# A change to a kernel

A Trainium2 kernel in raw Bass. Each change is traced through the code before it is run; then its result is given, and at the end why.

## The inputs

From the reference program:

~~~python
kernel_name = 'mk_xattn_seq_d2_seqx_r4_2b42ea'
~~~

The reference program's inputs, by name, type and shape:

~~~text
x: float32 [16, 256, 512]
ctx_2048: float32 [16, 256, 512]
mask_BxS2_bf1: bool [16, 256]
L0_xattn_ln1_w: float32 [512]
L0_xattn_ln1_b: float32 [512]
L0_xattn_ln2_w: float32 [512]
L0_xattn_ln2_b: float32 [512]
L0_xattn_maa_x: float32 [512]
L0_xattn_maa_w1: float32 [512, 160]
L0_xattn_maa_w2: float32 [5, 32, 512]
L0_xattn_maa_stack: float32 [5, 512]
L0_xattn_time_decay: float32 [512]
L0_xattn_decay_w1: float32 [512, 64]
L0_xattn_decay_w2: float32 [64, 512]
L0_xattn_faaaa: float32 [32, 16]
L0_xattn_Wr: float32 [512, 512]
L0_xattn_Wk: float32 [512, 512]
L0_xattn_Wv: float32 [512, 512]
L0_xattn_Wg: float32 [512, 512]
L0_xattn_Wo: float32 [512, 512]
L0_xattn_gn_w: float32 [512]
L0_xattn_gn_b: float32 [512]
L0_xattn_ffn_maa_k: float32 [512]
L0_xattn_ffn_maa_r: float32 [512]
L0_xattn_ffn_Wk: float32 [512, 512]
L0_xattn_ffn_Wr: float32 [512, 512]
L0_xattn_ffn_Wv: float32 [512, 512]
L1_xattn_ln1_w: float32 [512]
L1_xattn_ln1_b: float32 [512]
L1_xattn_q_w: float32 [512, 512]
L1_xattn_q_b: float32 [512]
L1_xattn_k_w: float32 [512, 512]
L1_xattn_k_b: float32 [512]
L1_xattn_v_w: float32 [512, 512]
L1_xattn_v_b: float32 [512]
L1_xattn_cproj_w: float32 [512, 512]
L1_xattn_cproj_b: float32 [512]
L1_xattn_ln2_w: float32 [512]
L1_xattn_ln2_b: float32 [512]
L1_xattn_fc_w: float32 [512, 2048]
L1_xattn_fc_b: float32 [2048]
L1_xattn_proj_w: float32 [2048, 512]
L1_xattn_proj_b: float32 [512]
~~~

## The kernel

This version passes the check below. Parts that the changes do not touch are left out, as marked.

~~~python
from contextlib import ExitStack
import concourse.bass as bass
from concourse import mybir
F32 = mybir.dt.float32
F32R = mybir.dt.float32r
U8 = mybir.dt.uint8
ALU = mybir.AluOpType
ACT = mybir.ActivationFunctionType
B, T, E = 16, 256, 512
EC = E // 128
TJ = T // 128
S = 16
# ... lines 13 to 20 left out
VA = ["ln1_w", "ln1_b", "maa_x", "maa_k", "maa_w", "maa_v", "maa_r", "maa_g", "time_decay", "bonus",
      "gn_w", "gn_b", "ln2_w", "ln2_b", "ffn_maa_k", "ffn_maa_r"]
VB = ["ln1_w", "ln1_b", "q_b", "k_b"]
VM = ["ln2_w", "ln2_b"]
QKVO = (1, 0, 2, 3)
def alone(eng, sem):
    eng.sem_inc(sem, 1)
class Steps:
    def __init__(self, sem, names):
        self.sem, self.names, self.per = sem, names, len(names)
    def count(self, b, name):
        return b * self.per + self.names.index(name) + 1
def later(b):
    return not isinstance(b, int) or b > 0
def build(nc, x, prev1, prev2, s0, ctxt, mask, vec_a, w_a, maa1, maa2, maa2b, dec1, dec2,
          vec_b, vec_m, w_b, fc_b, rows_b, ident, blocks, sel_in, sel_out, scratch, scratch2, out):
    ctx = ExitStack()
    with ctx:
        def sem(name):
            return ctx.enter_context(nc.semaphore(name))
# ... lines 41 to 44 left out
        W = sb(ctx, "W", [128, 6, EC, E])
# ... lines 46 to 100 left out
        xn2 = sb(ca, "xn2", [128, EC, T + 1])
        sx2 = xl[:, :, :].rearrange("p j (a t) -> p (j a) t", a=2)
        xk = sb(ca, "xk", [128, EC, T])
        xr = sb(ca, "xr", [128, EC, T])
        kk = sb(ca, "kk", [128, EC, T])
        tr = xk[:, :, :].rearrange("p (j a) t -> p j (a t)", a=2)
        def vcol(name, c):
            return va[:, VA.index(name), c:c + 1]
# ... lines 109 to 117 left out
        saved = sem("saved")
        halves = ["a", "b"]
        cs = range(EC)
        X_PE = steps("X_PE", ["turn_a", "turn_b", "hid"] + [f"mix{g}{h}" for g in range(NG) for h in halves])
        X_ACT = steps("X_ACT", [f"xn{c}" for c in cs] + ["h1", "h2"])
        X_DVE = steps("X_DVE", ["stat", "mean", "norm", "prev", "shift"] + [f"xx{c}" for c in cs]
                      + [f"mix{g}{c}" for g in range(NG) for c in cs])
        X_POOL = steps("X_POOL", ["eps", "rstd"] + [f"x5{g}{h}" for g in range(NG) for h in halves])
        P_PE = steps("P_PE", ["dh"] + [f"{n}{c}" for c in cs for n in ("zk", "vr")])
        P_ACT = steps("P_ACT", ["dh"] + [f"{n}{c}" for c in cs for n in ("ez", "w", "k", "v", "vhi", "r")])
        P_DVE = steps("P_DVE", [f"vlo{c}" for c in cs])
# ... lines 129 to 134 left out
        elements = [(c, e) for c in cs for e in range(NE)]
# ... lines 136 to 142 left out
        S_POOL = steps("S_POOL", [n for c in cs for q in qs for n in (f"s0{c}{q}", f"rs{c}{q}")])
        S_ACT = steps("S_ACT", [n for c in cs for n in (f"att{c}", f"sq{c}")])
        N_PE = steps("N_PE", [f"var{h}" for h in halves])
        N_ACT = steps("N_ACT", [f"sd{h}" for h in halves])
        N_DVE = steps("N_DVE", [f"{n}{c}" for c in cs for n in ("rstd", "norm", "affine", "gate")])
        K_PE = steps("K_PE", ["wo0", "wo1", "turn_a", "turn_b"] + [f"fk{h}" for h in halves]
                     + ["fr0", "fr1", "fv0", "fv1"])
        K_ACT = steps("K_ACT", [f"xn{c}" for c in cs] + [f"{n}{h}" for h in halves for n in ("relu", "kk")]
                      + ["th0", "th1"])
        K_DVE = steps("K_DVE", ["x10", "x11", "stat", "mean", "norm", "prev", "shift", "xk", "xr"]
# ... lines 153 to 168 left out
        def sp_x1(sp, b):
            if later(b):
                sp.wait_ge(K_DVE.sem, K_DVE.count(b - 1, "out1"))
            sp.dma_start(x1[:, :, :], x[b].rearrange("(j p) e -> p j e", p=128)).then_inc(x1_in, 16)
            sp.dma_start(pr2[:, :], prev2[b]).then_inc(x1_in, 16)
        def sp_save(sp, b):
            sp.wait_ge(K_DVE.sem, K_DVE.count(b, "out1"))
            sp.dma_start(scratch[b].rearrange("(j p) e -> p j e", p=128), tr[:, :, :]).then_inc(saved, 16)
# ... lines 177 to 190 left out
        def x_pe_hid(pe, b):
            pe.wait_ge(X_DVE.sem, X_DVE.count(b, "xx3"))
            pe.wait_ge(X_ACT.sem, X_ACT.count(b, "xn1"))
            for m, (o, n) in enumerate(((0, 128), (T, MAA))):
                for c in cs:
# ... lines 196 to 209 left out
        def x_act1(act, b):
            if later(b):
                act.wait_ge(X_DVE.sem, X_DVE.count(b - 1, "shift"))
            if later(b):
                act.wait_ge(X_POOL.sem, X_POOL.count(b - 1, f"x5{NG - 1}b"))
            for c in cs:
                act.wait_ge(X_PE.sem, X_PE.count(b, "turn_a" if c < 2 else "turn_b"))
                act.activation(xn[:, c, 1:T + 1], XB[c // 2][:, (c % 2) * T:(c % 2 + 1) * T], ACT.Identity,
                               bias=vcol("ln1_b", c), scale=vcol("ln1_w", c)).then_inc(X_ACT.sem, 1)
# ... lines 219 to 238 left out
        def x_dve_norm(dve, b):
            dve.wait_ge(X_POOL.sem, X_POOL.count(b, "rstd"))
            dve.wait_ge(X_DVE.sem, X_DVE.count(b, "mean"))
            for j in range(TJ):
                last = dve.tensor_scalar(x_t[:, j, :], x_t[:, j, :], mv[:, j, 0:1], rstd[:, j:j + 1],
                                         ALU.subtract, ALU.mult)
            last.then_inc(X_DVE.sem, 1)
        def x_dve_shift(dve, b):
# ... lines 247 to 251 left out
            dve.tensor_tensor(sx[:, :, :], xn[:, :, 0:T], xn[:, :, 1:T + 1], ALU.subtract).then_inc(X_DVE.sem, 1)
        def x_dve_xx(dve, b):
            dve.wait_ge(X_DVE.sem, X_DVE.count(b, "shift"))
            if later(b):
                dve.wait_ge(P_PE.sem, P_PE.count(b - 1, f"zk{EC - 1}"))
            for c in cs:
                dve.scalar_tensor_tensor(xx[:, c, :], sx[:, c, :], vcol("maa_x", c), xn[:, c, 1:T + 1],
                                         ALU.mult, ALU.add).then_inc(X_DVE.sem, 1)
        def x_dve2(dve, b, g):
# ... lines 261 to 266 left out
            for c in cs:
                if c % 2 == 0:
                    dve.wait_ge(X_PE.sem, X_PE.count(b, f"mix{g}{halves[c // 2]}"))
                dve.scalar_tensor_tensor(x5[:, g, c, :], XB[c // 2][:, (c % 2) * T:(c % 2 + 1) * T],
                                         va[:, VA.index("maa_k") + g, c:c + 1], sx[:, c, :],
                                         ALU.add, ALU.mult).then_inc(X_DVE.sem, 1)
        def x_pool1(pool, b):
# ... lines 274 to 279 left out
            pool.tensor_scalar(ve[:, :], mv[:, :, 1], 1.0, EPS, ALU.mult, ALU.add).then_inc(X_POOL.sem, 1)
            pool.wait_ge(X_POOL.sem, X_POOL.count(b, "eps"))
            pool.tensor_tensor(rstd[:, :], ve[:, :], mhalf[:, :], ALU.pow).then_inc(X_POOL.sem, 1)
        def x_pool2(pool, b, g):
            for h in range(2):
                pool.wait_ge(X_DVE.sem, X_DVE.count(b, f"mix{g}{2 * h + 1}"))
                pool.tensor_tensor(x5[:, g, 2 * h:2 * h + 2, :], x5[:, g, 2 * h:2 * h + 2, :],
                                   xn[:, 2 * h:2 * h + 2, 1:T + 1], ALU.add).then_inc(X_POOL.sem, 1)
        def project(pe, bank, half, wt, g, c):
            for i in cs:
                last = pe.matmul(bank[:, half * T:(half + 1) * T], W[:, wt, i, c * 128:(c + 1) * 128],
                                 x5[:, g, i, :], start=(i == 0), stop=(i == EC - 1))
            return last
        def p_pe(pe, b, c):
            if c == 0:
# ... lines 295 to 297 left out
                for i in cs:
# ... lines 299 to 318 left out
        def p_act(act, b, c):
# ... lines 320 to 332 left out
            act.activation(ez[:, :], PB[0][:, T:2 * T], ACT.Exp, bias=vcol("time_decay", c)).then_inc(P_ACT.sem, 1)
            act.wait_ge(P_ACT.sem, P_ACT.count(b, f"ez{c}"))
            act.activation(w_[:, c, :], ez[:, :], ACT.Exp, scale=-1.0).then_inc(P_ACT.sem, 1)
            act.activation(k_[:, c, :], PB[0][:, 0:T], ACT.Copy).then_inc(P_ACT.sem, 1)
        def p_act_vr(act, b, c, u):
# ... lines 338 to 342 left out
            act.activation(v_[:, c, :], PB[1][:, 0:T], ACT.Copy).then_inc(P_ACT.sem, 1)
# ... lines 344 to 347 left out
            act.activation(vhi[:, c, :], PB[1][:, 0:T], ACT.Copy).then_inc(P_ACT.sem, 1)
            if later(b):
                act.wait_ge(S_POOL.sem, S_POOL.count(b - 1, f"rs{c}{S // 2 - 1}"))
            act.activation(r_[:, c, :], PB[1][:, T:2 * T], ACT.Copy).then_inc(P_ACT.sem, 1)
        def p_dve(dve, b, c, u):
# ... lines 353 to 357 left out
            dve.tensor_tensor(vlo[:, c, :], v_[:, c, :], vhi[:, c, :].bitcast(F32), ALU.subtract)\
# ... lines 359 to 378 left out
        def g_dve(dve, b, h):
# ... lines 380 to 382 left out
            dve.scalar_tensor_tensor(g2[:, 2 * h:2 * h + 2, :], th[:, :, :], 1.0,
                                     PB[h][:, :].rearrange("p (c t) -> p c t", c=2), ALU.add, ALU.mult)\
# ... lines 385 to 387 left out
        def s_values(pe, b, c, e):
# ... lines 389 to 397 left out
            else:
                for n in range(2):
                    for part, v in enumerate((vhi, vlo)):
                        last = pe.matmul(value_bank(c, e)[:, n * T:(n + 1) * T], seli[:, 2 * e + n, :], v[:, c, :],
                                         start=(part == 0), stop=(part == 1))
# ... lines 403 to 425 left out
        def s_dve(dve, b, c, e):
# ... lines 427 to 432 left out
            if e == BONUS:
# ... lines 434 to 438 left out
                dve.tensor_tensor(zv[:, :], value_bank(c, e)[:, 0:T], v_[:, c, :], ALU.mult).then_inc(S_DVE.sem, 1)
# ... lines 440 to 442 left out
            elif c:
                dve.wait_ge(S_DVE.sem, S_DVE.count(b, f"scan{c - 1}{BONUS - 2 + e}"))
            dve.tensor_tensor(kv[:, e % 2], value_bank(c, e)[:, :].rearrange("p (e t) -> p e t", e=2),
                              k_[:, c, :].unsqueeze(1).broadcast_to([128, 2, T]), ALU.mult)\
# ... lines 447 to 450 left out
            elif c:
# ... lines 452 to 455 left out
            for n in range(2):
                d = 2 * e + n
                last = dve.tensor_tensor_scan(st[:, e % 2, n, 1:T + 1], w_[:, c, :], kv[:, e % 2, n, :],
                                              s0t[:, c, d:d + 1], ALU.mult, ALU.add)
            last.then_inc(S_DVE.sem, 1)
            if e == 1:
# ... lines 462 to 466 left out
                dve.scalar_tensor_tensor(ru[:, :], r_[:, c, :], vcol("bonus", c), k_[:, c, :], ALU.mult, ALU.mult)\
                   .then_inc(S_DVE.sem, 1)
        def s_pool(pool, b, c, q):
# ... lines 470 to 476 left out
            elif c:
# ... lines 478 to 487 left out
            elif c:
# ... lines 489 to 492 left out
            pool.tensor_tensor(rs[:, q % 2], st[:, q % 2, :, 0:T],
                               r_[:, c, :].unsqueeze(1).broadcast_to([128, 2, T]), ALU.mult)\
                .then_inc(S_POOL.sem, 1)
        def s_act(act, b, c, e):
# ... lines 497 to 504 left out
            act.activation(att[:, c, :], AB[:, 0:T], ACT.Copy).then_inc(S_ACT.sem, 1)
            act.activation(sq[:, c, :], AB[:, 0:T], ACT.Square).then_inc(S_ACT.sem, 1)
        def n_pe(pe, b, h):
            if later(b):
                if h:
                    pe.wait_ge(K_DVE.sem, K_DVE.count(b - 1, "rv1"))
# ... lines 511 to 524 left out
        def n_dve(dve, b, c):
# ... lines 526 to 528 left out
            dve.tensor_tensor(att[:, c, :], att[:, c, :], sq[:, c, :], ALU.mult).then_inc(N_DVE.sem, 1)
            dve.wait_ge(N_DVE.sem, N_DVE.count(b, f"norm{c}"))
            dve.tensor_scalar(att[:, c, :], att[:, c, :], half_gn[:, 0, c:c + 1], half_gn[:, 1, c:c + 1],
                              ALU.mult, ALU.add).then_inc(N_DVE.sem, 1)
            dve.wait_ge(N_DVE.sem, N_DVE.count(b, f"affine{c}"))
            dve.wait_ge(G_DVE.sem, G_DVE.count(b, "gb"))
            dve.tensor_tensor(att[:, c, :], att[:, c, :], g2[:, c, :], ALU.mult).then_inc(N_DVE.sem, 1)
        def k_pe_wo(pe, b, j, u):
            if u == 0:
                if j:
                    pe.wait_ge(K_DVE.sem, K_DVE.count(b, "x10"))
# ... lines 540 to 542 left out
            for c in (2 * u, 2 * u + 1):
                last = pe.matmul(KB[:, :], att[:, c, j * 128:(j + 1) * 128], W[:, WO, c, :],
# ... lines 545 to 547 left out
        def k_pe2(pe, b, h):
            if h:
                pe.wait_ge(K_ACT.sem, K_ACT.count(b, "xn1"))
            else:
                pe.wait_ge(K_DVE.sem, K_DVE.count(b, "norm"))
# ... lines 553 to 557 left out
        def k_pe_fk(pe, b, h, u):
            if u == 0:
                if h:
                    pe.wait_ge(K_ACT.sem, K_ACT.count(b, "relua"))
                else:
                    pe.wait_ge(K_DVE.sem, K_DVE.count(b, "xk"))
                    pe.wait_ge(K_ACT.sem, K_ACT.count(b, "xn3"))
            c = 2 * h + u
            for i in cs:
                last = pe.matmul(KB[:, u * T:(u + 1) * T], W[:, FWK, i, c * 128:(c + 1) * 128],
                                 xk[:, i, :], start=(i == 0), stop=(i == EC - 1))
            if u:
                last.then_inc(K_PE.sem, 1)
        def k_pe_fr(pe, b, j, u):
            if u == 0:
                if j == 0:
                    pe.wait_ge(K_DVE.sem, K_DVE.count(b, "xr"))
                pe.wait_ge(K_ACT.sem, K_ACT.count(b, "relub" if j == 0 else "th0"))
            for c in (2 * u, 2 * u + 1):
                last = pe.matmul(KB[:, :], xr[:, c, j * 128:(j + 1) * 128], Wf[:, 0, c, :],
# ... lines 578 to 580 left out
        def k_pe_fv(pe, b, j, u):
            if u == 0:
                if j:
                    pe.wait_ge(K_DVE.sem, K_DVE.count(b, "rv0"))
                else:
                    pe.wait_ge(K_ACT.sem, K_ACT.count(b, "th1"))
                    if not isinstance(b, int) or b < B - 1:
# ... lines 588 to 593 left out
        def k_act1(act, b, h):
            if h == 0:
                if later(b):
                    act.wait_ge(K_DVE.sem, K_DVE.count(b - 1, "xr"))
            act.wait_ge(K_PE.sem, K_PE.count(b, f"turn_{halves[h]}"))
            for c in (2 * h, 2 * h + 1):
                act.activation(xn2[:, c, 1:T + 1], KB[:, (c % 2) * T:(c % 2 + 1) * T], ACT.Identity,
                               bias=vcol("ln2_b", c), scale=vcol("ln2_w", c)).then_inc(K_ACT.sem, 1)
        def k_act_fk(act, b, h, u):
# ... lines 603 to 608 left out
            act.wait_ge(K_PE.sem, K_PE.count(b, f"fk{halves[h]}"))
# ... lines 610 to 612 left out
        def k_act_fr(act, b, j, u):
            if u == 0:
                return
            act.wait_ge(K_PE.sem, K_PE.count(b, f"fr{j}"))
            act.activation(tr[:, j, :], KB[:, :], ACT.Tanh, scale=0.5).then_inc(K_ACT.sem, 1)
        def k_dve_wo(dve, b, j, u):
# ... lines 619 to 622 left out
            dve.wait_ge(K_PE.sem, K_PE.count(b, f"wo{j}"))
            dve.tensor_tensor(x1[:, j, :], x1[:, j, :], KB[:, :], ALU.add).then_inc(K_DVE.sem, 1)
        def k_dve_stat(dve, b):
            dve.wait_ge(K_DVE.sem, K_DVE.count(b, "x11"))
            for j in range(TJ):
                last = dve.bn_stats(stat2[:, j, :], x1[:, j, :])
            last.then_inc(K_DVE.sem, 1)
            dve.wait_ge(K_DVE.sem, K_DVE.count(b, "stat"))
# ... lines 631 to 633 left out
            last.then_inc(K_DVE.sem, 1)
        def k_dve_norm(dve, b):
            dve.wait_ge(K_DVE.sem, K_DVE.count(b, "mean"))
            dve.wait_ge(K_POOL.sem, K_POOL.count(b, "rstd"))
            for j in range(TJ):
                last = dve.tensor_scalar(xl[:, j, :], x1[:, j, :], mv2[:, j, 0:1], rstd2[:, j:j + 1],
                                         ALU.subtract, ALU.mult)
            last.then_inc(K_DVE.sem, 1)
        def k_dve2(dve, b):
            dve.tensor_copy(xn2[:, :, 0], pr2[:, :]).then_inc(K_DVE.sem, 1)
# ... lines 644 to 659 stand in the diff
            dve.wait_ge(K_ACT.sem, K_ACT.count(b, f"th{j}"))
            dve.wait_ge(K_PE.sem, K_PE.count(b, f"fv{j}"))
            dve.scalar_tensor_tensor(tr[:, j, :], tr[:, j, :], 1.0, KB[:, :], ALU.add, ALU.mult)\
               .then_inc(K_DVE.sem, 1)
            dve.wait_ge(K_DVE.sem, K_DVE.count(b, f"rv{j}"))
            dve.scalar_tensor_tensor(tr[:, j, :], tr[:, j, :], 0.5, x1[:, j, :], ALU.mult, ALU.add)\
               .then_inc(K_DVE.sem, 1)
        def k_pool(pool, b):
            if later(b):
                pool.wait_ge(K_DVE.sem, K_DVE.count(b - 1, "norm"))
            pool.wait_ge(K_DVE.sem, K_DVE.count(b, "mean"))
            alone(pool, passed)
            pool.tensor_scalar(ve2[:, :], mv2[:, :, 1], 1.0, EPS, ALU.mult, ALU.add).then_inc(K_POOL.sem, 1)
            pool.wait_ge(K_POOL.sem, K_POOL.count(b, "eps"))
            pool.tensor_tensor(rstd2[:, :], ve2[:, :], mhalf[:, :], ALU.pow).then_inc(K_POOL.sem, 1)
        LAG = 2
        SLOTS = {
            -1: [("G", 0, 0, 0), ("N_out", -1, 2)], 0: [("G", 0, 0, 1), ("N_out", -1, 3)], 1: [("G", 0, 1, 0)],
# ... lines 678 to 687 stand in the diff
            35: [("fv", -1, 1, 1)],
        }
        TAIL = [("P_zk", 1, 3), ("X_xx", 2), ("P_vr", 1, 3, 0), ("P_vr", 1, 3, 1), ("N", 0, 1), ("S_begin", 1),
                ("X_hid", 2), ("save", -1)]
        def round_a(eng, p, i, lag):
            def do(name, ahead, *more):
                b = i + ahead
                if name in p and (not isinstance(b, int) or 0 <= b < B):
                    p[name](eng, b, *more)
            do("s0", 0)
            do("x", 2)
            do("x1", -1)
            for slot in range(-1, len(elements) + lag):
                if 0 <= slot < len(elements):
                    do("S", 0, *elements[slot])
                for name, ahead, *more in SLOTS.get(slot - lag, ()):
                    do(name, ahead, *more)
            for name, ahead, *more in TAIL:
                do(name, ahead, *more)
        def phase_a(eng, p, lag=0):
            def do(name, b, *more):
                if name in p:
                    p[name](eng, b, *more)
            for b in range(2):
                do("x", b)
                do("loads", b)
                for name in ("X_stat", "X_norm", "X_turn", "X_shift"):
                    do(name, b)
                if b:
                    do("proj_in", 0)
                    for c in cs:
                        do("P_zk", 0, c)
                        do("P_vr", 0, c, 0)
                        do("P_vr", 0, c, 1)
# ... lines 722 to 725 left out
                else:
                    for g in range(NG):
                        do("X_mix", 0, g)
            do("weights_in", 0)
            round_a(eng, p, 0, lag)
            round_a(eng, p, 1, lag)
            with eng.Fori(2, B - 2) as i:
                round_a(eng, p, i, lag)
            round_a(eng, p, B - 2, lag)
            round_a(eng, p, B - 1, lag)
            do("x1", B - 1)
# ... lines 737 to 743 stand in the diff
                    do(name, B - 1, *more, 1)
                    continue
                do(name, B - 1, *more)
        a_done = [X_PE, X_ACT, X_DVE, X_POOL, P_PE, P_ACT, P_DVE, G_PE, G_ACT, G_DVE, S_PE, S_DVE, S_POOL,
                  S_ACT, N_PE, N_ACT, N_DVE, K_PE, K_ACT, K_DVE, K_POOL]
        def end_a(eng):
            for s in a_done:
                eng.wait_ge(s.sem, B * s.per)
            eng.wait_ge(saved, 16 * B)
        ca.close()
        cb = ctx.enter_context(ExitStack())
        WQH = sb(cb, "WQH", [128, 4, EC, E], F32R)
        WQL = sb(cb, "WQL", [128, 4, EC, E], F32R)
# ... lines 757 to 785 left out
        b_in1 = sem("b_in1")
# ... lines 787 to 792 left out
        split_hi = sem("split_hi")
        split_lo = sem("split_lo")
        hs = range(AH)
        L_PE = steps("L_PE", ["turn_a", "turn_b", "k_a", "q_a", "k_b", "q_b"])
        L_ACT = steps("L_ACT", ["cxh"] + [f"{n}{c}" for c in cs for n in ("hn", "hnh")]
# ... lines 798 to 815 left out
        def bcol(name, c):
            return vb[:, VB.index(name), c:c + 1]
        def thirds(pe, dst, high, low, moving_high, moving_low, start, stop):
            pe.matmul(dst, high, moving_high, start=start, stop=False)
            pe.matmul(dst, high, moving_low, start=False, stop=False)
            return pe.matmul(dst, low, moving_high, start=False, stop=stop)
# ... lines 822 to 827 left out
        def l_pe(pe, b):
# ... lines 829 to 837 left out
        def l_pe_qk(pe, b, slot, c):
# ... lines 839 to 841 left out
            elif c == 2:
                pe.wait_ge(L_ACT.sem, L_ACT.count(b, f"{'qk'[slot]}1"))
            for i in cs:
                wc = slice(c * 128, (c + 1) * 128)
                last = thirds(pe, LB[slot][:, (c % 2) * T:(c % 2 + 1) * T], WQH[:, slot, i, wc], WQL[:, slot, i, wc],
# ... lines 847 to 849 left out
        def l_pe_v(pe, b, j, half):
            if half == 0:
                pe.wait_ge(L_ACT.sem, L_ACT.count(b, f"{'qk'[j]}3"))
            for c in (2 * half, 2 * half + 1):
                tok = slice(j * 128, (j + 1) * 128)
                last = thirds(pe, LB[j][:, :], cxh[:, c, tok], cxl[:, c, tok], WQH[:, 2, c, :], WQL[:, 2, c, :],
                              c == 0, c == EC - 1)
            if half:
                last.then_inc(V_PE.sem, 1)
        def l_act(act, b):
# ... lines 860 to 862 left out
            act.activation(cxh[:, :, :], cx[:, :, :], ACT.Copy).then_inc(L_ACT.sem, 1)
        def l_act_turn(act, b):
# ... lines 865 to 868 left out
            for c in cs:
                act.wait_ge(L_PE.sem, L_PE.count(b, f"turn_{halves[c // 2]}"))
                for dst in (hn[:, c, :], hnh[:, c, :]):
                    act.activation(dst, LB[c // 2][:, (c % 2) * T:(c % 2 + 1) * T], ACT.Identity,
                                   bias=bcol("ln1_b", c), scale=bcol("ln1_w", c)).then_inc(L_ACT.sem, 1)
        def l_act_qk(act, b, slot, h):
# ... lines 875 to 894 left out
        def l_dve_norm(dve, b):
            dve.wait_ge(L_DVE.sem, L_DVE.count(b, "mean"))
            dve.wait_ge(L_POOL.sem, L_POOL.count(b, "rstd"))
            for j in range(TJ):
                last = dve.tensor_scalar(h_in[:, j, :], h_in[:, j, :], bmv[:, j, 0:1], brstd[:, j:j + 1],
                                         ALU.subtract, ALU.mult)
            last.then_inc(L_DVE.sem, 1)
        def l_dve_low_cx(dve, b):
# ... lines 903 to 905 left out
            dve.tensor_tensor(cxl[:, :, :], cx[:, :, :], cxh[:, :, :].bitcast(F32), ALU.subtract)\
               .then_inc(L_DVE.sem, 1)
        def l_dve_low(dve, b):
# ... lines 909 to 911 left out
            dve.tensor_tensor(hnl[:, :, :], hn[:, :, :], hnh[:, :, :].bitcast(F32), ALU.subtract)\
               .then_inc(L_DVE.sem, 1)
        def l_dve_mask(dve, b):
            if later(b):
                dve.wait_ge(A_DVE.sem, A_DVE.count(b - 1, f"m{AH - 1}"))
            dve.tensor_scalar(mneg[:, :], mk8[:, :], 0.0, MASKED, ALU.is_equal, ALU.mult).then_inc(L_DVE.sem, 1)
        def l_dve_v(dve, b, j, half):
            if half == 0:
# ... lines 920 to 924 left out
            dve.tensor_tensor(vt[:, j, :], LB[j][:, :], rows[:, 0, :], ALU.add).then_inc(V_DVE.sem, 1)
        def l_pool(pool, b):
# ... lines 927 to 930 left out
            pool.tensor_scalar(bve[:, :], bmv[:, :, 1], 1.0, EPS, ALU.mult, ALU.add).then_inc(L_POOL.sem, 1)
# ... lines 932 to 935 left out
        def a_pe(pe, b, h):
# ... lines 937 to 979 left out
        def a_dve(dve, b, h):
            if h < AH:
# ... lines 982 to 990 left out
                for j in range(TJ):
                    last = dve.tensor_tensor_reduce(out=sc[:, h % NSC, j, :], in0=SB[h % 2][:, j * T:(j + 1) * T],
                                                    in1=mneg[:, :], scale=1.0, scalar=MASKED, op0=ALU.add, op1=ALU.max,
# ... lines 994 to 998 left out
                dve.tensor_scalar(nmx[:, h % 2, :], mx[:, h % 2, :], -SCALE, None, ALU.mult).then_inc(A_DVE.sem, 1)
            if 1 <= h <= AH:
# ... lines 1001 to 1004 left out
                for j in range(TJ):
                    last = dve.tensor_scalar(sc[:, n % NSC, j, :], sc[:, n % NSC, j, :], rden[:, n % 2, j:j + 1], None,
                                             ALU.mult)
                last.then_inc(A_DVE.sem, 1)
        def a_act(act, b, h):
            if 0 <= h - TURN < AH:
                n = h - TURN
                act.wait_ge(A_PE.sem, A_PE.count(b, f"t{n}"))
                act.activation(pt[:, n % 2], TBK[:, :].rearrange("p (i t) -> p i t", i=2), ACT.Copy).then_inc(A_ACT.sem, 1)
# ... lines 1014 to 1026 left out
        def c_pe_out(pe, b, j, half):
            if half == 0:
# ... lines 1029 to 1032 left out
            for c in (2 * half, 2 * half + 1):
                tok = slice(j * 128, (j + 1) * 128)
                last = thirds(pe, CB[:, :], aoh[:, c, tok], aol[:, c, tok], WQH[:, 3, c, :], WQL[:, 3, c, :],
                              c == 0, c == EC - 1)
            if half:
                last.then_inc(C_PE.sem, 1)
        def c_dve_low(dve, b, h):
# ... lines 1040 to 1042 left out
            half = slice(2 * h, 2 * h + 2)
            dve.tensor_tensor(aol[:, half, :], aot[:, half, :], aoh[:, half, :].bitcast(F32), ALU.subtract)\
               .then_inc(C_DVE.sem, 1)
        def c_dve_hid(dve, b, j, half):
            if half == 0:
# ... lines 1048 to 1051 left out
            dve.tensor_tensor(hb[:, j, :], CB[:, :], hb[:, j, :], ALU.add).then_inc(C_DVE.sem, 1)
        def c_act(act, b, h):
# ... lines 1054 to 1058 left out
            for dst in (aot[:, 2 * h:2 * h + 2, :], aoh[:, 2 * h:2 * h + 2, :]):
                act.activation(dst, OB[h][:, :].rearrange("p (c t) -> p c t", c=2), ACT.Copy).then_inc(C_ACT.sem, 1)
        def c_pool(pool, b):
            pool.wait_ge(hb_in, 16 * b + 16)
            pool.tensor_tensor(hb[:, :, :], hb[:, :, :], rows[:, 1, :].unsqueeze(1).broadcast_to([128, TJ, E]), ALU.add)\
                .then_inc(C_POOL.sem, 1)
        B_SLOTS = {
            0: [("L_v", 0, 1, 0), ("L_v", 0, 1, 1), ("C_low", -1, 1), ("C_hb", -1), ("L_stat", 1)], 1: [("L_v", 0, 0, 0)],
            2: [("L_v", 0, 0, 1)], 3: [("L_norm", 1)], 4: [("C_out", -1, 0, 0), ("L_cx", 1)], 5: [("L_turn", 1)],
            6: [("C_out", -1, 0, 1), ("L_low", 1)], 8: [("L_qk", 1, 1, 0)], 9: [("L_qk", 1, 1, 1), ("E_qk", 1, 1, 0)],
            10: [("C_out", -1, 1, 0)], 11: [("C_out", -1, 1, 1), ("hid", -1)],
            12: [("L_qk", 1, 0, 0)], 13: [("L_qk", 1, 0, 1), ("E_qk", 1, 0, 0)], 14: [("C_ao", 0, 0)], 15: [("C_low", 0, 0)],
            16: [("L_qk", 1, 1, 2)], 17: [("L_qk", 1, 1, 3), ("E_qk", 1, 1, 1), ("L_mask", 1)],
            18: [("L_qk", 1, 0, 2)], 19: [("L_qk", 1, 0, 3), ("C_ao", 0, 1), ("E_qk", 1, 0, 1)],
        }
        def round_b(eng, p, i, lag):
            def do(name, ahead, *more):
                b = i + ahead
                if name in p and (not isinstance(b, int) or 0 <= b < B):
                    p[name](eng, b, *more)
            do("hc", 1)
            do("hb", -1)
            for slot in range(AH + OUT + lag):
                if slot < AH + OUT:
                    do("A", 0, slot)
                for name, ahead, *more in B_SLOTS.get(slot - lag, ()):
                    do(name, ahead, *more)
        def phase_b(eng, p, lag=0):
# ... lines 1087 to 1096 stand in the diff
                round_b(eng, p, i, lag)
            round_b(eng, p, B - 1, lag)
            for name, *more in (("hb",), ("C_low", 1), ("C_hb",), ("C_out", 0, 0), ("C_out", 0, 1),
                                ("C_out", 1, 0), ("C_out", 1, 1), ("hid",)):
                do(name, B - 1, *more)
        b_done = [V_PE, V_DVE, L_PE, L_ACT, L_DVE, L_POOL, A_PE, A_ACT, A_DVE, C_PE, C_DVE, C_ACT, C_POOL]
        def end_b(eng):
            for s in b_done:
                eng.wait_ge(s.sem, B * s.per)
            eng.wait_ge(hid_out, 16 * B)
        cb.close()
        cc = ctx.enter_context(ExitStack())
        WMH = sb(cc, "WMH", [128, 8, EC, E], F32R)
        WML = sb(cc, "WML", [128, 8, EC, E], F32R)
# ... lines 1111 to 1114 left out
        hm = sb(cc, "hm", [128, TJ, E])
        mstat = sb(cc, "mstat", [128, TJ, 6])
        mmv = sb(cc, "mmv", [128, TJ, 2])
        mve = sb(cc, "mve", [128, TJ])
        mrstd = sb(cc, "mrstd", [128, TJ])
        y = sb(cc, "y", [128, EC, T])
        yh = sb(cc, "yh", [128, EC, T], F32R)
        yl = sb(cc, "yl", [128, EC, T], F32R)
        RING = 3
        gl = sb(cc, "gl", [128, 2, T])
        glh = sb(cc, "glh", [128, RING, T], F32R)
        gll = sb(cc, "gll", [128, RING, T], F32R)
        hp = sb(cc, "hp", [128, TJ, E])
        RAW_AT = (4, 5, 0, 1, 2, 3, 4, 5)
        c_in = sem("c_in")
        m_in2 = sem("m_in2")
        m_const = sem("m_const")
        hm_in = sem("hm_in")
        hp_in = sem("hp_in")
        stored = sem("stored")
        msplit_hi = sem("msplit_hi")
        msplit_lo = sem("msplit_lo")
        fs = range(FC)
        M_PE = steps("M_PE", ["turn_a", "turn_b"])
        M_ACT = steps("M_ACT", [f"y{c}" for c in cs])
        M_DVE = steps("M_DVE", ["stat", "mean", "norm"])
        M_POOL = steps("M_POOL", ["eps", "rstd"])
        Y_ACT = steps("Y_ACT", ["high"])
        Y_DVE = steps("Y_DVE", ["low"])
# ... lines 1144 to 1148 left out
        O_POOL = steps("O_POOL", ["hp"])
# ... lines 1150 to 1152 left out
        def sp_hm(sp, b):
            if later(b):
                sp.wait_ge(M_PE.sem, M_PE.count(b - 1, "turn_b"))
            sp.dma_start(hm[:, :, :], scratch2[b].rearrange("(j p) e -> p j e", p=128)).then_inc(hm_in, 16)
        def m_dve_stat(dve, b):
# ... lines 1158 to 1160 left out
            for j in range(TJ):
                last = dve.bn_stats(mstat[:, j, :], hm[:, j, :])
# ... lines 1163 to 1170 left out
        def m_pool(pool, b):
# ... lines 1172 to 1175 left out
            pool.tensor_scalar(mve[:, :], mmv[:, :, 1], 1.0, EPS, ALU.mult, ALU.add).then_inc(M_POOL.sem, 1)
            pool.wait_ge(M_POOL.sem, M_POOL.count(b, "eps"))
            pool.tensor_tensor(mrstd[:, :], mve[:, :], mhalf_m[:, :], ALU.pow).then_inc(M_POOL.sem, 1)
        def m_dve_norm(dve, b):
            dve.wait_ge(M_DVE.sem, M_DVE.count(b, "mean"))
            dve.wait_ge(M_POOL.sem, M_POOL.count(b, "rstd"))
            for j in range(TJ):
                last = dve.tensor_scalar(hm[:, j, :], hm[:, j, :], mmv[:, j, 0:1], mrstd[:, j:j + 1],
                                         ALU.subtract, ALU.mult)
            last.then_inc(M_DVE.sem, 1)
        def m_pe(pe, b):
# ... lines 1187 to 1189 left out
            for h in range(2):
                for c in (2 * h, 2 * h + 1):
                    for j in range(TJ):
                        o = (c % 2) * T + j * 128
                        last = pe.transpose(MB[h][:, o:o + 128], hm[:, j, c * 128:(c + 1) * 128], idn[:, :])
                last.then_inc(M_PE.sem, 1)
        def m_act(act, b):
            if later(b):
                act.wait_ge(Y_DVE.sem, Y_DVE.count(b - 1, "low"))
            for c in cs:
# ... lines 1200 to 1202 left out
        def y_act(act, b):
# ... lines 1204 to 1206 left out
            act.activation(yh[:, :, :], y[:, :, :], ACT.Copy).then_inc(Y_ACT.sem, 1)
        def y_dve(dve, b):
            dve.wait_ge(Y_ACT.sem, Y_ACT.count(b, "high"))
            dve.tensor_tensor(yl[:, :, :], y[:, :, :], yh[:, :, :].bitcast(F32), ALU.subtract).then_inc(Y_DVE.sem, 1)
        def f_pe(pe, b, c):
# ... lines 1212 to 1219 left out
            for i in cs:
                last = thirds(pe, FB[c % NB][:, 0:T], WMH[:, q, i, wc], WML[:, q, i, wc], yh[:, i, :], yl[:, i, :],
                              i == 0, i == EC - 1)
            last.then_inc(F_PE.sem, 1)
        def f_act(act, b, c):
# ... lines 1225 to 1232 left out
        def f_dve(dve, b, c):
# ... lines 1234 to 1241 left out
            dve.tensor_tensor(gll[:, c % RING, :], gl[:, c % 2, :], glh[:, c % RING, :].bitcast(F32), ALU.subtract)\
               .then_inc(F_DVE.sem, 1)
        def o_pe(pe, b, c):
# ... lines 1245 to 1248 left out
            for j in range(TJ):
                tok = slice(j * 128, (j + 1) * 128)
                last = thirds(pe, PRB[j][:, :], glh[:, c % RING, tok], gll[:, c % RING, tok], WMH[:, 4 + c // 4, c % 4, :],
                              WML[:, 4 + c // 4, c % 4, :], c == 0, c == FC - 1)
            last.then_inc(O_PE.sem, 1)
        def o_pool(pool, b):
            pool.wait_ge(hp_in, 16 * b + 16)
            pool.tensor_tensor(hp[:, :, :], hp[:, :, :], pbias[:, :].unsqueeze(1).broadcast_to([128, TJ, E]), ALU.add)\
                .then_inc(O_POOL.sem, 1)
        def o_dve(dve, b):
            dve.wait_ge(O_PE.sem, O_PE.count(b, f"o{FC - 1}"))
            dve.wait_ge(O_POOL.sem, O_POOL.count(b, "hp"))
            for j in range(TJ):
                dve.tensor_tensor(hp[:, j, :], PRB[j][:, :], hp[:, j, :], ALU.add).then_inc(O_DVE.sem, 1)
        def sp_hp(sp, b):
            if later(b):
                sp.wait_ge(stored, 16 * b)
            sp.dma_start(hp[:, :, :], scratch2[b].rearrange("(j p) e -> p j e", p=128)).then_inc(hp_in, 16)
        def sp_out(sp, b):
# ... lines 1268 to 1302 stand in the diff
                for name, ahead in C_SLOTS.get(c, ()):
                    do(name, ahead)
            do("Y", 1)
            for c in range(FC - OLAG, FC):
# ... lines 1307 to 1315 stand in the diff
            round_c(eng, p, B - 1)
        block = ctx.enter_context(nc.Block())
        loads_mix = [(seli32, sel_in), (va[:, :, :], vec_a), (idn[:, :], ident),
                     (m1[:, :, :], maa1.rearrange("(c p) n -> p c n", p=128)), (m2[:, :], maa2), (m2b[:, :], maa2b)]
        loads_proj = [(W[:, n, :, :], w_a[n].rearrange("(c p) e -> p c e", p=128)) for n in (WK, WV, WR)]
        loads_proj += [(d1[:, :, :], dec1.rearrange("(c p) n -> p c n", p=128)), (d2[:, :], dec2)]
        loads_a = [(blk[:, :, :], blocks), (selo[:, :, :], sel_out)]
        loads_a += [(W[:, n, :, :] if n < FWR else Wf[:, n - FWR, :, :], w_a[n].rearrange("(c p) e -> p c e", p=128))
                    for n in (WG, WO, FWK, FWR, FWV)] + [(vb[:, :, :], vec_b)]
        loads_q = [(W[:, n, :, :], w_b[n].rearrange("(c p) e -> p c e", p=128)) for n in range(4)]
        loads_b = [(rows[:, n, :], rows_b[n].partition_broadcast(128)) for n in range(2)]
        loads_m = [(W[:, RAW_AT[n], :, :], w_b[4 + n].rearrange("(c p) e -> p c e", p=128)) for n in range(8)]
        loads_c = [(vm[:, :, :], vec_m), (fcb[:, :], fc_b), (pbias[:, :], rows_b[2].partition_broadcast(128))]
        def sp_first_b(sp, b):
            sp.wait_ge(G_PE.sem, G_PE.count(b, "gb"))
            for dst, src in loads_q:
                sp.dma_start(dst, src).then_inc(q_in, 16)
        def sp_loads(sp, b):
            if b == 0:
                for dst, src in loads_proj:
# ... lines 1336 to 1348 stand in the diff
            eng.wait_ge(weights_in, 16 * len(loads_a))
        @block.sync
        def _(sp):
            for dst, src in loads_mix:
                sp.dma_start(dst, src).then_inc(mix_in, 16)
            phase_a(sp, {"x": sp_x, "loads": sp_loads, "s0": sp_s0, "x1": sp_x1, "save": sp_save, "first_b": sp_first_b})
            end_a(sp)
            sp_hc(sp, 0)
            for dst, src in loads_b:
                sp.dma_start(dst, src).then_inc(b_in1, 16)
            for n, (dst, src) in enumerate(loads_m[:6]):
                if n == 2:
                    sp.wait_ge(split_lo, len(QKVO))
                sp.dma_start(dst, src).then_inc(m_in, 16)
            phase_b(sp, {"hc": sp_hc, "hb": sp_hb, "hid": sp_hid})
# ... lines 1364 to 1370 stand in the diff
            act.wait_ge(mix_in, 16 * len(loads_mix))
            act.wait_ge(const_ready, 4)
            phase_a(act, {"weights_in": wait_weights, "X_turn": x_act1, "X_hid": x_act_hid, "P_zk": p_act, "P_vr": p_act_vr, "G": g_act,
# ... lines 1374 to 1387 stand in the diff
            dve.tensor_scalar(half_gn[:, 0:1, :], va[:, VA.index("gn_w"):VA.index("gn_w") + 1, :], 0.5, None, ALU.mult)\
               .then_inc(const_ready, 1)
            dve.tensor_scalar(half_gn[:, 1:2, :], va[:, VA.index("gn_b"):VA.index("gn_b") + 1, :], 0.5, None, ALU.mult)\
               .then_inc(const_ready, 1)
            dve.tensor_copy(seli[:, :, :], seli32).then_inc(const_ready, 1)
            dve.memset(small[:, 0:1], EPS).then_inc(const_ready, 1)
# ... lines 1394 to 1406 stand in the diff
            pool.wait_ge(b_const, 1)
            phase_a(pool, {"X_stat": x_pool1, "X_mix": x_pool2, "S": s_pool, "k_stat": k_pool}, LAG)
            end_a(pool)
            pool.memset(mhalf_b[:, :], -0.5).then_inc(b_const, 1)
            pool.wait_ge(b_const, 2)
            pool.wait_ge(b_in1, 16 * len(loads_b))
            phase_b(pool, {"L_stat": l_pool, "C_hb": c_pool})
            end_b(pool)
            pool.memset(mhalf_m[:, :], -0.5).then_inc(b_const, 1)
            pool.wait_ge(b_const, 3)
            pool.wait_ge(c_in, 16 * len(loads_c))
            phase_c(pool, {"M_stat": m_pool, "hp": o_pool})
        @block.tensor
        def _(pe):
            pe.wait_ge(mix_in, 16 * len(loads_mix))
            pe.wait_ge(const_ready, 4)
            phase_a(pe, {"proj_in": wait_proj, "weights_in": wait_weights, "X_turn": x_pe1, "X_hid": x_pe_hid, "X_mix": x_pe2, "P_zk": p_pe, "P_vr": p_pe_vr,
# ... lines 1424 to 1433 stand in the diff
    from concourse.bass_utils import run_bass_kernel_spmd
    a = {k: np.asarray(v) for k, v in inputs.items()}
    def l0(n):
        return a["L0_xattn_" + n]
    def l1(n):
        return a["L1_xattn_" + n]
    def cols(vectors):
        return np.ascontiguousarray(np.stack([v.reshape(EC, 128).T for v in vectors], axis=1))
    ctx_ = a["ctx_2048"]
    heads = np.arange(128) // S
    same = (heads[:, None] == heads[None, :]).astype(np.float32)
    index = np.arange(128) % S
    sel_in = same[:, None, :] * (index[:, None, None] == np.arange(S)[None, :, None]).astype(np.float32)
    sel_out = same[:, None, :] * ((index[None, None, :] == np.arange(S)[None, :, None]) - np.float32(1 / S)).astype(np.float32)
    arrays = {
# ... lines 1449 to 1454 left out
        "vec_a": cols([l0("ln1_w"), l0("ln1_b"), l0("maa_x"), *l0("maa_stack"), l0("time_decay"),
                       l0("faaaa").reshape(E), l0("gn_w"), l0("gn_b"), l0("ln2_w"), l0("ln2_b"),
                       l0("ffn_maa_k"), l0("ffn_maa_r")]),
# ... lines 1458 to 1485 left out
~~~

## The check

Each version is built for the chip and then run in the instruction-level simulator with its race detector on. The run must end, and the outputs must be finite and agree with the reference within bounds. A version can fail by a data race, a semaphore race, a deadlock, NaN or inf, wrong values, a read of memory that it has not written, or a refusal by the build. The simulator fills memory that was never written with NaN and refuses most reads of bytes that still belong to an earlier tile.

## Change 1, to the kernel above

~~~diff
--- before.py
+++ after.py
@@ -644,16 +644,22 @@
             dve.wait_ge(K_DVE.sem, K_DVE.count(b, "prev"))
             dve.wait_ge(K_ACT.sem, K_ACT.count(b, "xn3"))
             dve.tensor_tensor(sx2, xn2[:, :, 0:T], xn2[:, :, 1:T + 1], ALU.subtract).then_inc(K_DVE.sem, 1)
+        def k_dve_xk(dve, b):
             dve.wait_ge(K_DVE.sem, K_DVE.count(b, "shift"))
             if later(b):
+                dve.wait_ge(saved, 16 * b)
+            for c in cs:
+                last = dve.scalar_tensor_tensor(xk[:, c, :], sx2[:, c, :], vcol("ffn_maa_k", c), xn2[:, c, 1:T + 1],
+                                                ALU.mult, ALU.add)
+            last.then_inc(K_DVE.sem, 1)
+        def k_dve_xr(dve, b):
+            dve.wait_ge(K_DVE.sem, K_DVE.count(b, "shift"))
+            if later(b):
                 dve.wait_ge(K_PE.sem, K_PE.count(b - 1, "fr1"))
-            if later(b):
-                dve.wait_ge(saved, 16 * b)
-            for name, dst in (("ffn_maa_k", xk), ("ffn_maa_r", xr)):
-                for c in cs:
-                    last = dve.scalar_tensor_tensor(dst[:, c, :], sx2[:, c, :], vcol(name, c), xn2[:, c, 1:T + 1],
-                                                    ALU.mult, ALU.add)
-                last.then_inc(K_DVE.sem, 1)
+            for c in cs:
+                last = dve.scalar_tensor_tensor(xr[:, c, :], sx2[:, c, :], vcol("ffn_maa_r", c), xn2[:, c, 1:T + 1],
+                                                ALU.mult, ALU.add)
+            last.then_inc(K_DVE.sem, 1)
         def k_dve_fv(dve, b, j, u):
             if u == 0:
                 return
@@ -678,10 +684,11 @@
             2: [("G", 0, 1, 1), ("G_out", 0, 0)], 3: [("X_mix", 1, 0), ("G_out", 0, 1)], 4: [("wo", -1, 0, 0)],
             5: [("wo", -1, 0, 1)], 6: [("wo", -1, 1, 0)], 7: [("wo", -1, 1, 1)], 8: [("k_stat", -1), ("X_mix", 1, 1)],
             9: [("X_mix", 1, 2)], 10: [("P_zk", 1, 0), ("k_norm", -1)], 11: [("X_mix", 1, 3)],
-            12: [("k_turn", -1, 0), ("P_vr", 1, 0, 0)], 13: [("k_turn", -1, 1), ("X_mix", 1, 4), ("k_shift", -1)],
-            15: [("P_vr", 1, 0, 1)], 16: [("fk", -1, 0, 0)], 17: [("fk", -1, 0, 1)],
-            18: [("P_zk", 1, 1)], 19: [("fk", -1, 1, 0)], 20: [("fk", -1, 1, 1)], 21: [("P_vr", 1, 1, 0)],
-            22: [("P_vr", 1, 1, 1)], 23: [("fr", -1, 0, 0)], 24: [("fr", -1, 0, 1), ("X_stat", 2)],
+            12: [("k_turn", -1, 0), ("P_vr", 1, 0, 0)], 13: [("k_turn", -1, 1), ("X_mix", 1, 4)],
+            14: [("P_vr", 1, 0, 1), ("k_shift", -1)], 15: [("k_xk", -1)], 16: [("P_zk", 1, 1)], 17: [("fk", -1, 0, 0)],
+            18: [("fk", -1, 0, 1), ("k_xr", -1)], 19: [("P_vr", 1, 1, 0)], 20: [("fk", -1, 1, 0)],
+            21: [("fk", -1, 1, 1)], 22: [("P_vr", 1, 1, 1)],
+23: [("fr", -1, 0, 0)], 24: [("fr", -1, 0, 1), ("X_stat", 2)],
             25: [("fr", -1, 1, 0)], 26: [("fr", -1, 1, 1), ("X_norm", 2)], 27: [("P_zk", 1, 2)], 28: [("N", 0, 0)],
             29: [("P_vr", 1, 2, 0), ("X_turn", 2)], 30: [("N_out", 0, 0)], 31: [("P_vr", 1, 2, 1), ("X_shift", 2)],
             32: [("fv", -1, 0, 0)], 33: [("fv", -1, 0, 1), ("N_out", 0, 1)], 34: [("fv", -1, 1, 0)],
@@ -737,7 +744,7 @@
             do("first_b", B - 1)
             do("N_out", B - 1, 2)
             do("N_out", B - 1, 3)
-            for name, *more in (("wo", 0), ("wo", 1), ("k_stat",), ("k_norm",), ("k_turn", 0), ("k_turn", 1), ("k_shift",),
+            for name, *more in (("wo", 0), ("wo", 1), ("k_stat",), ("k_norm",), ("k_turn", 0), ("k_turn", 1), ("k_shift",), ("k_xk",), ("k_xr",),
                                 ("fk", 0), ("fk", 1), ("fr", 0), ("fr", 1), ("fv", 0), ("fv", 1), ("save",)):
                 if name in ("wo", "fk", "fr", "fv"):
                     do(name, B - 1, *more, 0)
@@ -1087,10 +1094,14 @@
             def do(name, b, *more):
                 if name in p:
                     p[name](eng, b, *more)
-            for name, *more in (("L_stat",), ("L_norm",), ("L_cx",), ("L_turn",), ("L_low",), ("split",), ("L_qk", 1, 0), ("L_qk", 1, 1),
+            if "split" in p:
+                p["split"](eng, 0)
+            for name, *more in (("L_stat",), ("L_norm",), ("L_cx",), ("L_turn",), ("L_low",), ("need",), ("L_qk", 1, 0), ("L_qk", 1, 1),
                                 ("E_qk", 1, 0), ("L_qk", 0, 0), ("L_qk", 0, 1), ("E_qk", 0, 0), ("L_qk", 1, 2),
                                 ("L_qk", 1, 3), ("E_qk", 1, 1), ("L_qk", 0, 2), ("L_qk", 0, 3), ("E_qk", 0, 1), ("L_mask",)):
                 do(name, 0, *more)
+            for name in ("split", "need"):
+                do(name, 1)
             round_b(eng, p, 0, lag)
             round_b(eng, p, 1, lag)
             with eng.Fori(2, B - 1) as i:
@@ -1268,35 +1279,35 @@
             sp.wait_ge(O_DVE.sem, O_DVE.count(b, "out1"))
             sp.dma_start(out[b].rearrange("(j p) e -> p j e", p=128), hp[:, :, :]).then_inc(stored, 16)
         C_SLOTS = {0: [("hp", 0)], 1: [("hm", 1)], 5: [("M_stat", 1)], 7: [("M_norm", 1)], 9: [("M_turn", 1)]}
-        PARTS = (0, 4, 1, 5, 2, 3, 6, 7)
-        SPLIT_AT = (0, 3, 6, 9)
-        def parts_at(c):
-            n = 2 * SPLIT_AT.index(c)
-            return [(k, PARTS[k]) for k in (n, n + 1)]
-        def sp_msplit(sp, c):
-            if c == SPLIT_AT[1]:
+        PARTS = (0, 4, 1, 5, 2, 6, 3, 7)
+        def sp_part(sp, k):
+            if k == 2:
+                sp.wait_ge(msplit_lo, 1)
+                sp.dma_start(*loads_m[6]).then_inc(m_in2, 16)
+            elif k == 3:
                 sp.wait_ge(msplit_lo, 3)
-                for dst, src in loads_m[6:]:
-                    sp.dma_start(dst, src).then_inc(m_in2, 16)
-        def act_msplit(act, c):
-            for k, n in parts_at(c):
-                if k == 6:
-                    act.wait_ge(m_in2, 32)
-                act.activation(WMH[:, n], W[:, RAW_AT[n]], ACT.Copy).then_inc(msplit_hi, 1)
-        def dve_msplit(dve, c):
-            for k, n in parts_at(c):
-                dve.wait_ge(msplit_hi, k + 1)
-                dve.tensor_tensor(WML[:, n], W[:, RAW_AT[n]], WMH[:, n].bitcast(F32), ALU.subtract).then_inc(msplit_lo, 1)
-        def wait_msplit(eng, c):
-            eng.wait_ge(msplit_lo, 2 * SPLIT_AT.index(c) + 2)
+                sp.dma_start(*loads_m[7]).then_inc(m_in2, 16)
+        def act_part(act, k):
+            if PARTS[k] >= 6:
+                act.wait_ge(m_in2, 16 * (PARTS[k] - 5))
+            act.activation(WMH[:, PARTS[k]], W[:, RAW_AT[PARTS[k]]], ACT.Copy).then_inc(msplit_hi, 1)
+        def dve_part(dve, k):
+            n = PARTS[k]
+            dve.wait_ge(msplit_hi, k + 1)
+            dve.tensor_tensor(WML[:, n], W[:, RAW_AT[n]], WMH[:, n].bitcast(F32), ALU.subtract).then_inc(msplit_lo, 1)
+        def pe_need(pe, k):
+            pe.wait_ge(msplit_lo, k + 1)
         def round_c(eng, p, i):
             def do(name, ahead, *more):
                 b = i + ahead
                 if name in p and (not isinstance(b, int) or 0 <= b < B):
                     p[name](eng, b, *more)
             for c in fs:
-                if isinstance(i, int) and i == 0 and c in SPLIT_AT[1:] and "split" in p:
-                    p["split"](eng, c)
+                if isinstance(i, int) and i == 0:
+                    if c % 2 and c < 12 and "part" in p:
+                        p["part"](eng, (c + 3) // 2)
+                    if c % 2 == 0 and c >= 4 and "need" in p:
+                        p["need"](eng, c // 2)
                 do("F", 0, c)
                 if c >= OLAG:
                     do("O", 0, c - OLAG)
@@ -1307,9 +1318,10 @@
                 do("O", 0, c)
             do("out", 0)
         def phase_c(eng, p):
-            for name in ("hm", "M_stat", "M_norm", "M_turn", "Y", "split_0"):
+            for name, n in (("hm", 0), ("part", 0), ("M_stat", 0), ("M_norm", 0), ("part", 1), ("M_turn", 0), ("Y", 0),
+                            ("need", 1)):
                 if name in p:
-                    p[name](eng, 0)
+                    p[name](eng, n)
             round_c(eng, p, 0)
             with eng.Fori(1, B - 1) as i:
                 round_c(eng, p, i)
@@ -1336,13 +1348,18 @@
                     sp.dma_start(dst, src).then_inc(proj_in, 16)
                 for dst, src in loads_a:
                     sp.dma_start(dst, src).then_inc(weights_in, 16)
-        def dve_split(dve, b):
-            for n, w in enumerate(QKVO):
+        def act_split(act, half):
+            for w in QKVO[2 * half:2 * half + 2]:
+                act.activation(WQH[:, w], W[:, w], ACT.Copy).then_inc(split_hi, 1)
+        def dve_split(dve, half):
+            for n in (2 * half, 2 * half + 1):
                 dve.wait_ge(split_hi, n + 1)
-                dve.tensor_tensor(WQL[:, w], W[:, w], WQH[:, w].bitcast(F32), ALU.subtract).then_inc(split_lo, 1)
-            dve.wait_ge(b_in1, 16 * len(loads_b))
-        def pe_split(pe, b):
-            pe.wait_ge(split_lo, len(QKVO))
+                dve.tensor_tensor(WQL[:, QKVO[n]], W[:, QKVO[n]], WQH[:, QKVO[n]].bitcast(F32), ALU.subtract)\
+                   .then_inc(split_lo, 1)
+            if half:
+                dve.wait_ge(b_in1, 16 * len(loads_b))
+        def pe_split(pe, half):
+            pe.wait_ge(split_lo, 2 * half + 2)
         def wait_proj(eng, b):
             eng.wait_ge(proj_in, 16 * len(loads_proj))
         def wait_weights(eng, b):
@@ -1364,7 +1381,7 @@
             end_b(sp)
             for dst, src in loads_c:
                 sp.dma_start(dst, src).then_inc(c_in, 16)
-            phase_c(sp, {"split": sp_msplit, "hm": sp_hm, "hp": sp_hp, "out": sp_out})
+            phase_c(sp, {"part": sp_part, "hm": sp_hm, "hp": sp_hp, "out": sp_out})
             sp.wait_ge(stored, 16 * B)
         @block.scalar
         def _(act):
@@ -1374,14 +1391,11 @@
                           "S": s_act, "N": n_act, "k_turn": k_act1, "fk": k_act_fk, "fr": k_act_fr})
             end_a(act)
             act.wait_ge(q_in, 16 * len(loads_q))
-            for n in QKVO:
-                act.activation(WQH[:, n], W[:, n], ACT.Copy).then_inc(split_hi, 1)
-            phase_b(act, {"L_cx": l_act, "L_turn": l_act_turn, "E_qk": l_act_qk, "A": a_act, "C_ao": c_act})
+            phase_b(act, {"split": act_split, "L_cx": l_act, "L_turn": l_act_turn, "E_qk": l_act_qk, "A": a_act, "C_ao": c_act})
             end_b(act)
             act.wait_ge(m_in, 16 * 6)
             act.wait_ge(c_in, 16 * len(loads_c))
-            act_msplit(act, 0)
-            phase_c(act, {"split": act_msplit, "M_turn": m_act, "Y": y_act, "F": f_act})
+            phase_c(act, {"part": act_part, "M_turn": m_act, "Y": y_act, "F": f_act})
         @block.vector
         def _(dve):
             dve.wait_ge(mix_in, 16 * len(loads_mix))
@@ -1394,13 +1408,13 @@
             dve.wait_ge(const_ready, 4)
             phase_a(dve, {"weights_in": wait_weights, "X_stat": x_dve1, "X_norm": x_dve_norm, "X_shift": x_dve_shift, "X_xx": x_dve_xx,
                           "X_mix": x_dve2, "P_vr": p_dve, "G_out": g_dve, "S": s_dve, "N_out": n_dve,
-                          "wo": k_dve_wo, "k_stat": k_dve_stat, "k_norm": k_dve_norm, "k_shift": k_dve2,
+                          "wo": k_dve_wo, "k_stat": k_dve_stat, "k_norm": k_dve_norm, "k_shift": k_dve2, "k_xk": k_dve_xk, "k_xr": k_dve_xr,
                           "fv": k_dve_fv}, LAG)
             end_a(dve)
             phase_b(dve, {"split": dve_split, "L_stat": l_dve, "L_norm": l_dve_norm, "L_cx": l_dve_low_cx, "L_low": l_dve_low, "L_mask": l_dve_mask, "L_v": l_dve_v,
                           "A": a_dve, "C_low": c_dve_low, "C_out": c_dve_hid}, 1)
             end_b(dve)
-            phase_c(dve, {"split_0": dve_msplit, "split": dve_msplit, "M_stat": m_dve_stat, "M_norm": m_dve_norm, "Y": y_dve, "F": f_dve, "out": o_dve})
+            phase_c(dve, {"part": dve_part, "M_stat": m_dve_stat, "M_norm": m_dve_norm, "Y": y_dve, "F": f_dve, "out": o_dve})
         @block.gpsimd
         def _(pool):
             pool.memset(mhalf[:, :], -0.5).then_inc(b_const, 1)
@@ -1424,10 +1438,10 @@
                          "G": g_pe, "S": s_pe, "S_begin": s_pe_begin, "N": n_pe, "wo": k_pe_wo, "k_turn": k_pe2,
                          "fk": k_pe_fk, "fr": k_pe_fr, "fv": k_pe_fv})
             end_a(pe)
-            phase_b(pe, {"split": pe_split, "L_turn": l_pe, "L_qk": l_pe_qk, "L_v": l_pe_v, "A": a_pe,
+            phase_b(pe, {"need": pe_split, "L_turn": l_pe, "L_qk": l_pe_qk, "L_v": l_pe_v, "A": a_pe,
                          "C_out": c_pe_out})
             end_b(pe)
-            phase_c(pe, {"split_0": wait_msplit, "split": wait_msplit, "M_turn": m_pe, "F": f_pe, "O": o_pe})
+            phase_c(pe, {"need": pe_need, "M_turn": m_pe, "F": f_pe, "O": o_pe})
 def kernel(**inputs):
     import numpy as np
     import concourse.bacc as bacc
~~~

### Trace

1. Hunks in order.
 - 644: `k_dve2` is cut into shift, `k_dve_xk` and `k_dve_xr` (buffers `xk`, `xr`, `sx2`, `xn2`; semaphores K_DVE, K_PE, `saved`).
 - 678: SLOTS moves: `k_shift` 13→14, new `k_xk` 15 and `k_xr` 18, `P_vr 1,0,1` 15→14, `P_zk 1,1` 18→16, `fk` one slot later, `P_vr 1,1,0` 21→19.
 - 737: the epilogue of batch B-1 gains the two names.
 - 1087: "split" half 0 goes first, then "need", then half 1 of both (`WQH`, `WQL`, `split_hi`, `split_lo`).
 - 1268: phase C splitting becomes per part: `PARTS` reordered, `sp_part`, `act_part`, `dve_part`, `pe_need` (`W`, `WMH`, `WML`, `m_in2`, `msplit_hi`, `msplit_lo`).
 - 1307: `phase_c` list. 1336: split functions take a half. 1364 to 1424: the dictionaries.

2. Is `xk` overwritten too early now that `k_dve_xk` no longer waits on `fr1`? `tr` aliases `xk`. It waits `saved, 16 * b`, so the save of batch b-1 is complete. That save was issued after `K_DVE.count(b, "out1")`, which follows `fv1`, and PE issues fk and fr before fv, with matmuls completing in program order. The readers are finished. `xr` keeps its own wait on `fr1` of b-1. Closed.

3. Are the K_DVE counts still in order? The printed list is "prev", "shift", "xk", "xr". Slots 14, 15 and 18 increment in that order, and no other K_DVE name stands between (wo at 5 and 7, fv at 33). Both new functions wait on "shift" before reading `sx2`. The reuse of `xn2` in `k_act1` waits "xr" of b-1. The epilogue runs `k_shift`, `k_xk`, `k_xr`, then fk. Closed.

4. Can PE hang at fk? PE slot 17 waits "xk", which is DVE item 15, run in DVE loop slot 17 after its S element 17. The chunks look nine elements long, so element 17 would be the bonus of chunk 1. If its values are issued at or before PE's S 17, which precedes the item, they do not depend on fk. An unchanged pair is tighter: PE `fv -1,1,0` at 34 waits `rv0`, which is DVE item 33 in loop 35, after element 35. So values run at least one element ahead. DVE loop 16 runs item 14: `k_shift` needs `xn3` from ACT item 13, earlier than anything blocking. No cycle appears.

5. `P_zk 1,1` at 16 overwrites `k_[:, 1]` and `w_[:, 1]` while chunk 1 may still be running to element 17. Does ACT wait there on work that needs ACT? Its guard is in the lines left out. A wait on scan 7 or on the bonus needs DVE to reach 16 or 17. Before element 17, the latest ACT items that DVE needs are 13 and 14; PE item 16 needs `PB[0]`, released by ACT at item 10. No printed line forms a cycle. fk moves by one slot, but the KB order turn, fk, fr, fv is unchanged, as is the P_PE order zk0, vr0, zk1, vr1.

6. Phase B. `QKVO = (1, 0, 2, 3)`: half 0 gives slots 1 and 0, the ones `L_qk` reads. PE waits `split_lo` 2 before them and 4 before round 0, where `L_v` reads slot 2. DVE makes half 0 at the very start from ACT's half 0, so PE's wait resolves. SP's `sp.wait_ge(split_lo, len(QKVO))` before `loads_m[2]` needs DVE half 1, which comes after the prelude. The prelude needs `sp_hc(sp, 0)`, issued earlier, and nothing later from SP. `rows` is first read by DVE in round 0, after the moved wait on `b_in1`. Closed.

7. Phase C, memory. `RAW_AT = (4, 5, 0, 1, 2, 3, 4, 5)`: part 6 reuses W[4] (part 0, k=0) and part 7 reuses W[5] (part 1, k=2). `sp_part` waits `msplit_lo` 1 before `loads_m[6]` and 3 before `loads_m[7]`. Both overwrites are safe.

8. Phase C, coverage. Odd c from 1 to 11 gives k = 2 to 7. PE needs: c=4 waits 3 (part 1 ready), c=6 waits 4 (part 5), c=8 waits 5 (part 2), c=10 waits 6 (part 6), c=12 waits 7 (part 3), c=14 waits 8 (part 7). F at 4, 8, 12 is covered. O at 4, 8, 12 is covered if OLAG is at least 2; its definition is left out.

9. Phase C, `m_in2`. SP at c=1 runs `sp.dma_start(*loads_m[6]).then_inc(m_in2, 16)`. At c=3 it runs `sp.wait_ge(msplit_lo, 3)` and `sp.dma_start(*loads_m[7]).then_inc(m_in2, 16)`. ACT at k=5 (c=7, `PARTS[5]` = 6) runs `act.wait_ge(m_in2, 16 * (PARTS[k] - 5))`, that is 16; at k=7 it waits 32. Is load 6 complete before load 7 can increment? SP's wait between them is on `msplit_lo` 3: parts k=0, 1, 2, whose raw data came with `m_in`. The only other wait on SP's way is `sp_hm` for batch 1, on `M_PE` turn_b of batch 0, which does not depend on load 6 either. Nothing makes SP or `msplit_lo` 3 wait for load 6.

10. Could ACT's position save it? ACT reaches the wait after its own k=4. That places neither DMA's completion before it, and it does not hold back load 7. So both transfers can be in flight when ACT waits for 16. The Trainium skill, "DMA: Bandwidth & Descriptors", states that up to 16 engines increment separately, that completion is not FIFO per issuing engine, and that two DMAs in flight on one semaphore can pass a lower multiple of 16 early. The value 16 can be made of load 7's increments, or of a mix. The earlier code waited for 32 only, which just the full pair meets. Other printed shared-semaphore loads (`mix_in`, `m_in`, `c_in`, `weights_in`) are waited at their totals.

11. Weighing. If the wait passes early, ACT copies a partly loaded W[4] into `WMH[:, 6]`. The primary defect is a wait that different, unordered increments can satisfy, with the data hazard as its consequence. It exists on every schedule as missing order, and the race detector should name the semaphore. The rest traces clean, apart from the unseen guards of step 5. The forecast is a semaphore race on `m_in2` in phase C.

Verdict before the run: it fails with a semaphore race (chance of passing: 14 in 100).

### Result

The version failed with a semaphore race.

~~~text
SemaphoreRace: Activation (I-1774) waits for semaphore $153 m_in2 >= 16, which can be met by SP (I-302) (incremented it to 16) and also by SP (I-306) (incremented it to 32): on hardware the wait may pass after either.
~~~

## Trying a fix

Steps 9 and 10 found it: the message's Activation wait `m_in2 >= 16` is `act_part` at k=5, and SP's I-302 and I-306 are `loads_m[6]` and `loads_m[7]`. Load 7 must follow load 6's completion; one SP wait supplies that without another semaphore.

~~~diff
--- before.py
+++ after.py
@@ -1287,4 +1287,5 @@
             elif k == 3:
                 sp.wait_ge(msplit_lo, 3)
+                sp.wait_ge(m_in2, 16)
                 sp.dma_start(*loads_m[7]).then_inc(m_in2, 16)
         def act_part(act, k):
~~~

With SP waiting for 16 before it issues load 7, only load 6 can supply the first 16, and load 7's increments come after those counted. No cycle arises: load 6 needs only `msplit_lo` 1 and is issued at c=1, while SP waits at c=3. The remaining risk is a fault in the later rounds of phase C, such as O coverage if the hidden OLAG is below 2; that is unlikely. Chance of passing: 90 in 100.

The patched version passed the check.

The run confirms that the fault is gone and that the schedule held, the coverage left open with OLAG included; the patched version was not run on a chip. That coverage belongs to the first round of phase C, the only one that calls `part` and `need`, and not to the later rounds. The patch cures the fault and keeps the change, but gives up the overlap of loads 6 and 7. "Load 7 must follow load 6's completion" holds for this repair alone: a semaphore for each load, waited at 16 in `act_part`, would also do.

## Why change 1 failed

A wait for at least a count is safe from an increment that it did not count and that can also meet it only if that increment is ordered after the wait or after the increments it counted. Load 7's was ordered after neither. The kernel before the change waited only for 32, the full total of both loads.

The results on a chip can be wrong. The Trainium skill's DMA page says that a wait on a shared semaphore can pass before the earlier DMA has landed, so `WMH[:, 6]` could be copied from stale `W[:, 4]`.

The trace in hindsight. The forecast of the trace was right. Step 9 decided it, and step 10 drew the consequence from the completion order of DMAs. The counts of steps 8 and 9 recompute: c of 1 to 11 gives k of 2 to 7, PE's waits run from 3 to 8, and the ACT waits are 16 and 32.

Steps 4 and 5 rested on guards in lines left out and on a guess about chunk length ("look nine elements long"); step 8 left OLAG open. The patched version keeps that schedule and those waits and adds one wait on SP, so under the check they hold. The skill's page supports the harm on a chip, but no run shows it.

To carry over. When a wait for the total of several DMAs on one semaphore is split into waits for each DMA, check that each later DMA is issued only after the earlier one has completed or after the wait for the earlier one has passed, or that each DMA has its own semaphore.
